# A change to a kernel

A Trainium2 kernel in raw Bass. Each change is traced through the code before it is run; then its result is given, and at the end why.

## The inputs

From the reference program:

~~~python
kernel_name = 'mk_flamingo_gated_d2_seqx_r4_c6ae40'
~~~

The reference program's inputs, by name, type and shape:

~~~text
x: float32 [16, 128, 512]
ctx_512: float32 [16, 128, 128]
g_xattn: float32 [2]
g_ffn: float32 [2]
L0_xattn_Wq: float32 [2048, 512]
L0_xattn_w_kc_q: float32 [16, 128, 384]
L0_xattn_w_kc_kv: float32 [16, 128, 128]
L0_xattn_W_qr: float32 [16, 384, 64]
L0_xattn_W_kr: float32 [16, 128, 64]
L0_xattn_Wo: float32 [512, 2048]
L0_ffn_Wr: float32 [512, 8]
L0_ffn_br: float32 [8]
L0_ffn_W1: float32 [512, 2048]
L0_ffn_b1: float32 [2048]
L0_ffn_W2: float32 [2048, 512]
L0_ffn_b2: float32 [512]
L0_ffn_A1: float32 [8, 16, 512]
L0_ffn_B1: float32 [8, 2048, 16]
L0_ffn_A2: float32 [8, 16, 2048]
L0_ffn_B2: float32 [8, 512, 16]
L1_xattn_Wq: float32 [512, 512]
L1_xattn_Wkv_expand: float32 [1024, 128]
L1_xattn_Wout: float32 [512, 512]
L1_ffn_U: float32 [8, 512, 64]
L1_ffn_V: float32 [8, 64, 512]
L1_ffn_W1: float32 [512, 512]
L1_ffn_b1: float32 [512]
L1_ffn_W2: float32 [512, 8]
L1_ffn_b2: float32 [8]
~~~

## The kernel

This version passes the check below. Parts that the changes do not touch are left out, as marked.

~~~python
from contextlib import ExitStack
import numpy as np
import concourse.bass as bass
from concourse import mybir
ALU = mybir.AluOpType
ACT = mybir.ActivationFunctionType
AX = mybir.AxisListType.X
F32 = mybir.dt.float32
FR = mybir.dt.float32r
BF16 = mybir.dt.bfloat16
U32 = mybir.dt.uint32
NT = 2048
# ... lines 13 to 17 left out
SC3 = float(1.0 / np.sqrt(np.float32(32)))
# ... lines 19 to 21 left out
    def mark(self, key):
        self.n += 1
        assert self.at.setdefault(key, self.n) == self.n, key
        return self.sem, self.by
# ... lines 26 to 34 left out
    def mark(self, key):
        return self.count.mark((self.name, key))
    def __getitem__(self, key):
        return self.count[self.name, key]
class Psum:
    def __init__(self, on_pe, banks):
        self.on_pe, self.banks = on_pe, banks
        self.place, self.before, self.last, self.reader = {}, {}, [None] * 8, {}
# ... lines 43 to 45 left out
    def ap(self, key):
        return self.banks[self.place[key]]
# ... lines 48 to 50 left out
    def fill(self, key):
        return self.on_pe.mark(("full", key))
    def full(self, key):
        return self.on_pe["full", key]
    def drain(self, key, reader):
        self.reader[key] = reader
        return reader.mark(("read", key))
# ... lines 58 to 66 left out
    def then_inc(self, sem, by):
        return self
class Engine:
    def __init__(self, e):
        self.e, self.had = e, {}
    def wait_ge(self, sem, n):
        if self.e is not None and self.had.get(id(sem), 0) < n:
            self.e.wait_ge(sem, n)
            self.had[id(sem)] = n
    def matmul(self, o, w, x, start, stop):
        return self.e.matmul(o, w, x, start=start, stop=stop, skip_group_check=True) if self.e else Nothing()
# ... lines 78 to 81 left out
    def copy(self, o, x):
        return self.e.tensor_copy(o, x) if self.e else Nothing()
# ... lines 84 to 109 left out
    def memset(self, o, v):
        return self.e.memset(o, v) if self.e else Nothing()
    def dma(self, o, x):
        return self.e.dma_start(o, x) if self.e else Nothing()
# ... lines 114 to 117 left out
def build(nc, i, out):
    ctx = ExitStack()
    with ctx:
# ... lines 121 to 129 left out
        on_pe, on_act, on_dve, on_pool = (sig(n) for n in ("on_pe", "on_act", "on_dve", "on_pool"))
        ps = Psum(on_pe, [ctx.enter_context(nc.psum_tensor(f"bank{k}", [128, 512], F32)) for k in range(8)])
        with ExitStack() as st0:
            sb("low", [128, 21120], F32, st0)
# ... lines 134 to 136 left out
        STG = sb("STG", [128, 3456], F32)
# ... lines 138 to 155 left out
        MM = sb("MM", [128, 4, 24], F32)
        mA, mB, mR = MM[:, :, 0:8], MM[:, :, 8:16], MM[:, :, 16:24]
# ... lines 158 to 165 left out
        TM = sb("TM", [128, 4, 512], FR, st12)
        WAB = sb("WAB", [128, 2112], FR, st12)
        SEL = sb("SEL", [128, 4, 128], FR, st12)
        sb("pad2", [128, 64], F32, st12)
        with ExitStack() as st1:
            PT = sb("PT", [128, 2048], FR, st1)
            Pb = sb("Pb", [128, 1024], F32, st1)
            CT = sb("CT", [128, 2048], FR, st1)
# ... lines 174 to 177 left out
            Q = sb("Q", [128, 512], F32, st1)
# ... lines 179 to 196 left out
        KVT, KVL, WKR = ar(30720, 1024), ar(31744, 1024), ar(24576, 2048)
        kvc = MSK[:, 0, :].rearrange("p (b d) -> p b d", b=4)
        tB = MSK[:, 1, :].rearrange("p (b d) -> p b d", b=4)
        GA = [(ar(3072 * p, 512), ar(3072 * p + 512, 512)) for p in range(8)]
        GG = [[(ar(3072 * p + 1024 + 512 * j, 512), ar(3072 * p + 2048 + 512 * j, 512)) for j in range(2)]
# ... lines 202 to 211 left out
        slots = [STG[:, 512 * k:512 * k + 512] for k in range(6)]
        FB = [(ar(2048 * f, 512), ar(2048 * f + 512, 512), ar(2048 * f + 1024, 512), ar(2048 * f + 1536, 512))
# ... lines 214 to 251 left out
            return xt[:, :].rearrange("p (h c t) -> p h c t", h=2, c=4)
        def xh(xt, c, sl=None):
            v = xv(xt)
            return (v[:, 0, c, :], v[:, 1, c, :]) if sl is None else (v[:, 0, c, sl], v[:, 1, c, sl])
        d_ib = sig("d_ib", 16)
        d_id, d_g, d_cs, d_wk, d_kvc, d_sel = (sig(n, 16) for n in ("d_id", "d_g", "d_cs", "d_wk", "d_kvc", "d_sel"))
        d_c2, d_c4 = sig("d_c2", 16), sig("d_c4", 16)
        d_Kq, d_Wr, d_Wq, d_Kc, d_Wo = ([sig(f"{n}{k}", 16) for k in range(2)] for n in ("d_Kq", "d_Wr", "d_Wq", "d_Kc", "d_Wo"))
        d_slot = [sig(f"d_slot{k}", 16) for k in range(6)]
        d_fs = [d_slot[0], d_slot[1], sig("d_a1b", 16), sig("d_a2b", 16)]
        d_ba = sig("d_ba", 16)
        d_xr = [sig(f"d_xr{k}", 16) for k in range(5)]
        t_xr = [sig(f"t_xr{k}", 16) for k in range(5)]
        d_xf = [sig(f"d_xf{k}", 16) for k in range(4)]
        t_xf = [sig(f"t_xf{k}", 16) for k in range(4)]
        d_x4 = [sig(f"d_x4{k}", 16) for k in range(8)]
        t_x4 = [sig(f"t_x4{k}", 16) for k in range(8)]
        t_py, d_pz = sig("t_py", 16), sig("d_pz", 16)
        t_vy = [sig(f"t_vy{k}", 16) for k in range(2)]
        d_vz = [sig(f"d_vz{k}", 16) for k in range(4)]
        t_ly = sig("t_ly", 16)
        t_l4 = [sig(f"t_l4{k}", 16) for k in range(4)]
        t_p3, d_p3 = sig("t_p3", 16), sig("d_p3", 16)
        def kinds(count, names):
            return [Part(count, n) for n in names.split()]
        wo_ok, cu_ok, cm_ok, tl_ok = kinds(on_pe, "wo_ok cu_ok cm_ok tl_ok")
        c_tg, hi_ok, fh_ok, re_ok, al_ex, ex_ok = kinds(on_act, "c_tg hi_ok fh_ok re_ok al_ex ex_ok")
        ve_ok, xn_ok, nb_ok, rc_ok, rx_ok, ms_ok = kinds(on_dve, "ve_ok xn_ok nb_ok rc_ok rx_ok ms_ok")
        xA_ok, TA_ok, TB_ok, s2_ok, s3_ok, t_ok = kinds(on_dve, "xA_ok TA_ok TB_ok s2_ok s3_ok t_ok")
        ms2_ok, tl_ok2, tl_sum, al_in, ix_ok = kinds(on_dve, "ms2_ok tl_ok2 tl_sum al_in ix_ok")
# ... lines 282 to 288 stand in the diff
            xr_at[key] = len(held) % 5
            xr_before[key] = held[-5] if len(held) >= 5 else None
            held.append(key)
        def after1(m):
            return (0, m + 1) if m + 1 < NM else (1, 0)
        def after2(m):
            return (1, m + 1) if m + 1 < NM else (2, 0)
        def after3(m):
            return (2, m + 1) if m + 1 < NM else (3, 0)
        for tb in range(4):
            xr_take("ln", 0, 0, tb)
        for m in range(NM):
            for tb in range(4):
                xr_take("ln", *after1(m), tb)
            for tb in range(4):
                xr_take("fin", 0, m, tb)
        for m in range(NM):
            for tb in range(4):
                xr_take("ln", *after2(m), tb)
            for tb in range(4):
                xr_take("tail", 1, m, tb)
        xr_take("cx", 0)
        xr_take("ln", 2, 1, 0)
        def ln3_tiles(u):
            m, g = divmod(u, 4)
            of = after3(m) if g < 3 else ((2, m + 2) if m + 2 < NM else (3, 0))
            return [(*of, tb) for tb in ((1, 2), (3,), (), (0,))[g]] if u < 15 else []
        for u in range(16):
            for tile in ln3_tiles(u):
                xr_take("ln", *tile)
# ... lines 319 to 385 left out
        fl_ap = [slots[0], slots[1], a1b, a2b]
# ... lines 387 to 404 left out
        w4 = [(kind, c, hi[:, 512 * c:512 * c + 512], lo[:, 512 * c:512 * c + 512], i[name][c])
              for kind, (hi, lo), name in (("E", E4, "W1E"), ("V", V4, "VT"), ("U", U4, "U")) for c in range(4)]
# ... lines 407 to 431 left out
        def tensor(pe):
# ... lines 433 to 438 left out
            def ln_turn(ph, m, tb, bank):
# ... lines 440 to 446 left out
                ins.then_inc(*ps.fill(key))
            def kv_turn(m):
# ... lines 449 to 453 left out
                ins.then_inc(*ps.fill(("kvT", m)))
            def prep_a(p):
# ... lines 456 to 465 left out
                ins.then_inc(*ps.fill(("M", p)))
            def prep_b(p):
# ... lines 468 to 470 left out
                for h in range(2):
# ... lines 472 to 475 left out
                    pe.matmul(k[:, :], kc[:, h, :], wo[:, h, :], True, True).then_inc(*ps.fill(("G", p, h)))
# ... lines 477 to 485 left out
                ins.then_inc(*ps.fill(("A", p)))
            def q1(u):
                m, p = divmod(u, 8)
                hi, lo = GA[p]
# ... lines 490 to 493 left out
                for c in range(4):
                    s = slice(128 * c, 128 * c + 128)
                    ins = mm3(k[:, :], (hi[:, s], lo[:, s]), xh(xt_of(0, m), c), c == 0, c == 3)
                ins.then_inc(*ps.fill(("q", u)))
            def k1(u):
                m, p = divmod(u, 8)
                s = slice(128 * p, 128 * p + 128)
                hi, lo = halves(WKR, 1024)
# ... lines 502 to 504 left out
                pe.wait_ge(*wkr_ok[0])
                mm3(k[:, :], (hi[:, s], lo[:, s]), halves(KVT, 512), True, True).then_inc(*ps.fill(("k", u)))
            def scores1(u):
# ... lines 508 to 512 left out
                for b in range(4):
                    s = slice(128 * b, 128 * b + 128)
                    for j in range(2):
                        ins = pe.matmul(ks[j][:, s], Q[64 * j:64 * j + 64, s], K[64 * j:64 * j + 64, s], True, True)
                        if b == 3:
                            ins.then_inc(*ps.fill(("s", u, j)))
            def turn1(u):
                for half in range(2):
                    k = ps.take(("pt", u, half), ring4.next())
                    pe.wait_ge(*ps.free(("pt", u, half)))
                    pe.wait_ge(*nm_ok[u, half])
# ... lines 524 to 526 left out
                    ins.then_inc(*ps.fill(("pt", u, half)))
            def pv1(u, parts=(0, 1)):
                m, p = divmod(u, 8)
                ring = Ring((4, 5)) if u == NU - 1 else ring4
                hi, lo = halves(KVL, 512)
                v = PT[:, :].rearrange("p (h j t) -> p h j t", h=2, j=2)
                for half in parts:
# ... lines 534 to 536 left out
                    if by_dma(u):
                        pe.wait_ge(*pz_ok[u])
# ... lines 539 to 542 left out
                    for n in range(2):
                        s = slice(128 * (2 * half + n), 128 * (2 * half + n) + 128)
                        ins = mm3(k[:, 256 * n:256 * n + 256].rearrange("p (j t) -> p j t", j=2), (hi[:, s], lo[:, s]),
                                  (v[:, 0, :, s], v[:, 1, :, s]), True, True)
                    ins.then_inc(*ps.fill(key))
            def wo1(u, blocks):
                m, p = divmod(u, 8)
                for b in blocks:
# ... lines 551 to 560 left out
                    if p == 7:
                        ins.then_inc(*ps.fill(("acc", m, b)))
                    elif b % 2:
                        ins.then_inc(*wo_ok.mark((u, half)))
            def router_mm(m, bank):
                k = ps.take(("rl", m), bank)
                pe.wait_ge(*ps.free(("rl", m)))
                pe.wait_ge(*wab_ok[2])
                pe.wait_ge(*xt_ok(1, m))
                for c in range(4):
                    s = slice(136 * c + 128, 136 * c + 136)
                    ins = mm3(k[0:8, :], (WAh[:, s], WAl[:, s]), xh(XT0, c), c == 0, c == 3)
                ins.then_inc(*ps.fill(("rl", m)))
            def router_t1(m, bank):
                k = ps.take(("t1", m), bank)
                pe.wait_ge(*ps.free(("t1", m)))
                for c in range(4):
                    s = slice(136 * c, 136 * c + 128)
                    ins = mm3(k[:, :], (WAh[:, s], WAl[:, s]), xh(XT0, c), c == 0, c == 3)
                ins.then_inc(*ps.fill(("t1", m)))
            def router_turn(m, bank):
                k = ps.take(("rt", m), bank)
                pe.wait_ge(*ps.free(("rt", m)))
                pe.wait_ge(*ps.drained(("rl", m)))
                for tb in range(4):
                    ins = pe.transpose(k[:, 8 * tb:8 * tb + 8], rbc[0:8, 128 * tb:128 * tb + 128], ident[0:8, 0:8])
                ins.then_inc(*ps.fill(("rt", m)))
            def mask_turn(m, bank):
                k = ps.take(("mt", m), bank)
                pe.wait_ge(*ps.free(("mt", m)))
                pe.wait_ge(*ms_ok[m])
                for tb in range(4):
# ... lines 593 to 615 stand in the diff
                k = ps.take(("z1", F), 6 + F % 2)
                pe.wait_ge(*ps.free(("z1", F)))
                pe.wait_ge(*xt_ok(1, F // 16))
                pe.wait_ge(*f_ok[f, 1])
                for c in range(4):
                    s = slice(128 * c, 128 * c + 128)
                    ins = mm3(k[:, :], (h1[:, s], l1[:, s]), xh(XT0, c), c == 0, False)
                if f == 15:
                    ins.then_inc(*tl_ok.mark(("x", F // 16)))
            def stA1(F):
                pe.wait_ge(*ba_ok[F])
                pe.wait_ge(*TA_ok[F // 16])
                mm3(ps.ap(("z1", F))[:, :], (BA[:, F % 3, 0, :], BA[:, F % 3, 1, :]), (TM[:, 0, :], TM[:, 1, :]),
                    False, True).then_inc(*ps.fill(("z1", F)))
            def stB(F):
                k = ps.take(("z2", F), ps.place["z1", F])
                pe.wait_ge(*ps.free(("z2", F)))
                pe.wait_ge(*TB_ok[F // 16])
                mm3(k[:, :], (BA[:, F % 3, 0, :], BA[:, F % 3, 1, :]), (TM[:, 2, :], TM[:, 3, :]),
                    False, True).then_inc(*ps.fill(("z2", F)))
            def stCu(F):
                m, f = divmod(F, 16)
                H = AHf[F % 2]
                A2 = (BA[:, F % 3, 2, :], BA[:, F % 3, 3, :])
                if f == 0:
                    ps.take(("u4", m), 4)
                    ps.take(("u5", m), 5)
                    pe.wait_ge(*ps.free(("u4", m)))
                    pe.wait_ge(*ps.free(("u5", m)))
                pe.wait_ge(*s2_ok[F])
                ins = mm3(ps.banks[4][:, :], A2, (H[0], H[1]), f == 0, f == 15)
                if f == 15:
                    ins.then_inc(*ps.fill(("u4", m)))
                ins = mm3(ps.banks[5][:, :], A2, (H[2], H[3]), f == 0, f == 15)
                ins.then_inc(*(ps.fill(("u5", m)) if f == 15 else cu_ok.mark(F)))
# ... lines 651 to 662 left out
            def tail_mm(m):
                pe.wait_ge(*ms2_ok[m])
                for tb in range(4):
                    s = slice(128 * tb, 128 * tb + 128)
                    mm3(ps.banks[tb][:, :], (AHt[m][0][:, s], AHt[m][1][:, s]), (B2h, B2l),
                        False, True).then_inc(*ps.fill(("acc2", m, tb)))
# ... lines 669 to 723 left out
            def cx_turn(m, ring):
# ... lines 725 to 731 left out
                ins.then_inc(*ps.fill(("cxT", m)))
# ... lines 733 to 775 left out
            def v3(m):
                for b in range(4):
# ... lines 778 to 782 left out
                    mm3(k[:, :], (CXT[:, 0, s], CXT[:, 1, s]), WV, True, True).then_inc(*ps.fill(("v3", m, b)))
            def q3(u, ring):
                m, g = divmod(u, 4)
                hi, lo = G3[g]["Q"]
# ... lines 787 to 790 left out
                for c in range(4):
                    s = slice(128 * c, 128 * c + 128)
                    ins = mm3(k[:, :], (hi[:, s], lo[:, s]), xh(xt_of(2, m), c), c == 0, c == 3)
                ins.then_inc(*ps.fill(("q3", u)))
            def k3(u, ring):
# ... lines 796 to 800 left out
                mm3(k[:, :], G3[g]["K"], (CXT[:, 0, :], CXT[:, 1, :]), True, True).then_inc(*ps.fill(("k3", u)))
            def scores3(u):
# ... lines 803 to 810 left out
                for b in range(4):
                    s = slice(128 * b, 128 * b + 128)
                    for j in range(4):
                        ins = pe.matmul(ks[j][:, s], Q3[32 * j:32 * j + 32, s], K3[32 * j:32 * j + 32, s], False, True)
                        if b == 3:
                            ins.then_inc(*ps.fill(("s3", u, j)))
            def turn3(u, ring):
                for b in (2, 3):
# ... lines 819 to 824 left out
                    ins.then_inc(*ps.fill(("pt3", u, b)))
            def av3(u, ring):
# ... lines 827 to 844 left out
                ins.then_inc(*ps.fill(("av", u)))
            def wo3(m, b):
# ... lines 847 to 854 left out
                ins.then_inc(*ps.fill(("w3", m, b)))
            def h4(m, ebs, ring):
                for eb in ebs:
# ... lines 858 to 864 left out
                    ins.then_inc(*ps.fill(("h4", m, eb)))
            def logits_a(m):
# ... lines 867 to 873 left out
                ins.then_inc(*ps.fill(("lt", m)))
            def logits_b(m):
# ... lines 876 to 880 left out
                ins.then_inc(*ps.fill(("lg", m)))
# ... lines 882 to 923 left out
            def vx4(m, tb):
# ... lines 925 to 930 left out
                ins.then_inc(*ps.fill(("vx", m, tb)))
            def turn4(m, tb):
# ... lines 933 to 937 left out
                ins.then_inc(*ps.fill(("vt", m, tb)))
            def out4(m, tb):
# ... lines 940 to 946 left out
                ins.then_inc(*ps.fill(("o4", m, tb)))
# ... lines 948 to 969 left out
        def scalar(ac):
# ... lines 971 to 1006 left out
            def scores1(u):
                for j in range(2):
# ... lines 1009 to 1012 left out
                    elif j == 0:
                        ac.wait_ge(*wkr_ok[0])
# ... lines 1015 to 1041 left out
                    if u:
                        ac.wait_ge(*ps.full(("pv", u - 1, 1)))
                    hi_of(key, PT[:, 512 * half:512 * half + 512], ps.ap(key)[:, :])
            def w_hi(f):
                for half in range(2):
                    b = fl_buf[f, half]
                    ac.wait_ge(*d_fs[b]["f", f, half])
                    if f >= 9:
                        ac.wait_ge(*ps.full(("acc", 3, 3)))
                    else:
                        ac.wait_ge(*ct_read(24 + (2048 * f + 2047) // 3072, 1))
                    ac.act(FB[f][2 * half], fl_ap[b], ACT.Copy).then_inc(*fh_ok.mark((f, half)))
            def router_mm(m):
                ac.wait_ge(*ps.full(("rl", m)))
                if m:
                    ac.wait_ge(*t_ok[16 * m - 1])
                ac.act(rbc[0:8, :], ps.ap(("rl", m))[0:8, :], ACT.Copy).then_inc(*ps.drain(("rl", m), on_act))
            def router_t1(m):
                ac.wait_ge(*ps.full(("t1", m)))
                if m:
                    ac.wait_ge(*t_ok[16 * m - 1])
                else:
                    ac.wait_ge(*f_ok[5, 1])
                ac.act(a1b, ps.ap(("t1", m))[:, :], ACT.Copy).then_inc(*ps.drain(("t1", m), on_act))
            def router(m):
                ac.wait_ge(*rx_ok[m])
                ac.act(rt[:, :, :], rt[:, :, :], ACT.Exp).then_inc(*re_ok.mark(m))
                ac.wait_ge(*c_mh[1])
                ac.act(tabx[:, 1:2], tabx[:, 0:1], ACT.Gelu_apprx_tanh)
            def mask_turn(m):
# ... lines 1072 to 1077 stand in the diff
                hi_of(("TA", m), TM[:, 0, :], a2b)
                ac.wait_ge(*ps.full(("mS", m)))
                ac.wait_ge(*ps.full(("rt", m)))
                ac.act(rbc, ps.ap(("mS", m))[:, :], ACT.Copy).then_inc(*ps.drain(("mS", m), on_act))
            def masks_b(m):
                ac.wait_ge(*ps.drained(("mB", m)))
                ac.wait_ge(*ps.full(("mR", m)))
                hi_of(("TB", m), TM[:, 2, :], a2b)
            def masks_c(m):
                if m:
                    ac.wait_ge(*ms2_ok[m - 1])
                else:
                    ac.wait_ge(*kvr_ok[3])
                ac.act(MSK[:, 0, :], ps.ap(("mA", m))[:, :], ACT.Copy).then_inc(*ps.drain(("mA", m), on_act))
                ac.act(MSK[:, 1, :], ps.ap(("mR", m))[:, :], ACT.Copy).then_inc(*ps.drain(("mR", m), on_act))
            ac.wait_ge(*d_g[0])
            ac.act(tg[:, :], g4[:, :], ACT.Tanh).then_inc(*c_tg.mark(0))
            for tb in range(4):
                ln_turn(0, 0, tb)
            prep_b(0)
            kv_turn(0)
            for u in range(NU + 3):
                m, p = divmod(u, 8)
                if 3 <= u < NU:
                    split1p(u - 3)
                if 1 <= u <= NU:
                    scores1(u - 1)
                if u < NU:
                    q1(u)
                if 3 <= u < NU:
# ... lines 1108 to 1135 left out
            def gelu1(F):
# ... lines 1137 to 1140 left out
                else:
                    ac.wait_ge(*ps.drained(("mB", F // 16)))
# ... lines 1143 to 1317 left out
        def vector(ve_):
            e = ve_
            def lo_of(key, o, x, hi):
                e.wait_ge(*hi_ok[key])
                return e.tt(o, x, hi.bitcast(F32), ALU.subtract)
# ... lines 1323 to 1347 left out
            def ln_split(ph, m, tb):
                v = xv(xt_of(ph, m))[:, :, :, 128 * tb:128 * tb + 128].rearrange("p h n (j c) -> p h n j c", j=4)
                lo_of(("lnT", ph, m, tb), v[:, 1], xr_ap("ln", ph, m, tb).rearrange("p (j n c) -> p n j c", j=4, n=4),
                      v[:, 0]).then_inc(*lz_ok.mark((ph, m, tb)))
            def ln_turn(ph, m, tb):
                key = "lnT", ph, m, tb
                v = xv(xt_of(ph, m))[:, :, :, 128 * tb:128 * tb + 128]
                lo_of(key, v[:, 1], ps.ap(key)[:, :].rearrange("p (c t) -> p c t", c=4), v[:, 0]).then_inc(*ps.drain(key, on_dve))
            def kv_turn(m):
                key = "kvT", m
                hi, lo = halves(KVT, 512)
                lo_of(key, lo, ps.ap(key)[:, :], hi).then_inc(*ps.drain(key, on_dve))
            def prep_a(p):
# ... lines 1361 to 1363 left out
                e.copy(Msb[:, :], ps.ap(("M", p))[:, 0:128]).then_inc(*ps.drain(("M", p), on_dve))
            def prep_b(p):
                for h in range(2):
                    hi, lo = GG[p][h]
                    lo_of(("G", p, h), lo, ps.ap(("G", p, h))[:, :], hi).then_inc(*ps.drain(("G", p, h), on_dve))
                hi, lo = GA[p]
                lo_of(("A", p), lo, ps.ap(("A", p))[:, :], hi).then_inc(*ps.drain(("A", p), on_dve))
            def largest1(u):
                for j in range(2):
                    S = sm[:, j, :]
                    e.wait_ge(*ps.full(("s", u, j)))
                    if u:
                        e.wait_ge(*nm_ok[u - 1, j])
# ... lines 1377 to 1385 left out
            def k1(u):
# ... lines 1387 to 1389 left out
                e.copy(K[:, :], ps.ap(("k", u))[:, :]).then_inc(*ps.drain(("k", u), on_dve))
            def pv1(u, parts=(0, 1)):
                for half in parts:
                    key = "pv", u, half
                    hi, lo = CT[:, 512 * half:512 * half + 512], CT[:, 1024 + 512 * half:1536 + 512 * half]
                    lo_of(key, lo, ps.ap(key)[:, :], hi).then_inc(*ps.drain(key, on_dve))
            def blocks1(u):
                for j in range(2):
                    e.wait_ge(*nm_ok[u, j])
# ... lines 1399 to 1401 left out
            def split1p(u):
                lo_of(("pz", u), blocks_in(PT[:, 1024:2048]), blocks_out(PZ), blocks_in(PT[:, 0:1024])).then_inc(*pz_ok.mark(u))
            def turn1(u):
                for half in range(2):
                    key = "pt", u, half
                    hi, lo = PT[:, 512 * half:512 * half + 512], PT[:, 1024 + 512 * half:1536 + 512 * half]
                    lo_of(key, lo, ps.ap(key)[:, :], hi).then_inc(*ps.drain(key, on_dve))
# ... lines 1409 to 1438 left out
                for tb in range(4):
                    a = chain(e.max8(m8[:, tb, :], rt[:, tb, :]))
                e.wait_ge(*a)
                for tb in range(4):
                    e.max_index(ix[:, tb, :], m8[:, tb, :], rt[:, tb, :]).then_inc(*ix_ok.mark((m, tb)))
            w1_at = {}
            def router_b(m):
                par = m % 2
                e.wait_ge(*ix_ok[m, 3])
                c = chain(e.copy(rt[:, :, :], ix[:, :, :]))
                r1 = chain(e.recip(S(2), m8[:, :, 0]))
                iob = io8[:, :].unsqueeze(1).to_broadcast([128, 4, 8])
                e.wait_ge(*c)
                e1 = chain(e.tt(mA, iob, bc(rt[:, :, 0], 8), ALU.is_equal))
                e2 = chain(e.tt(mB, iob, bc(rt[:, :, 1], 8), ALU.is_equal))
                e.wait_ge(*r1)
                r = chain(e.tt(S(3), S(2), m8[:, :, 1], ALU.mult))
                e.wait_ge(*e1)
                e1 = chain(e.ts(mA, mA, 2.0, None, ALU.mult, None))
                e.wait_ge(*e2)
                e2 = chain(e.ts(mB, mB, 2.0, None, ALU.mult, None))
                e.wait_ge(*r)
                e.wait_ge(*e2)
                r = chain(e.tt(mR, mB, bc(S(3), 8), ALU.mult))
                e.wait_ge(*r)
                e.tt(mB, mB, mA, ALU.subtract).then_inc(*ms_ok.mark(m))
                q2 = chain(e.tt(w12c[:, par, :], m8[:, :, 0], m8[:, :, 1], ALU.add))
                e.wait_ge(*q2)
                chain(e.ts(w12c[:, par, :], w12c[:, par, :], tg[:, 1:2], None, ALU.mult, None))
# ... lines 1468 to 1474 stand in the diff
                if m:
                    e.wait_ge(*s3_ok[16 * m - 1])
                e.tt(a2b, ps.ap(("mA", m))[:, :], a1b, ALU.mult).then_inc(*xA_ok.mark(m))
                lo_of(("TA", m), TM[:, 1, :], a2b, TM[:, 0, :]).then_inc(*TA_ok.mark(m))
                e.wait_ge(*ps.full(("mB", m)))
                e.wait_ge(*TA_ok[m])
                e.tt(a2b, ps.ap(("mB", m))[:, :], a1b, ALU.mult).then_inc(*ps.drain(("mB", m), on_dve))
            def masks_b(m):
                lo_of(("TB", m), TM[:, 3, :], a2b, TM[:, 2, :]).then_inc(*TB_ok.mark(m))
            ln_pre(0, 0, 0)
            ln_pre(0, 0, 1)
            ln_norm(0, 0, 0)
            ln_pre(0, 0, 2)
            ln_norm(0, 0, 1)
            ln_pre(0, 0, 3)
            ln_norm(0, 0, 2)
            ln_turn(0, 0, 0)
            ln_norm(0, 0, 3)
            ln_turn(0, 0, 1)
            prep_a(0)
            ln_turn(0, 0, 2)
            ln_turn(0, 0, 3)
            prep_b(0)
            kv_turn(0)
            for u in range(NU + 3):
                m, p = divmod(u, 8)
                if u + 1 < 8:
                    prep_a(u + 1)
                if 1 <= u <= NU:
# ... lines 1504 to 1553 left out
            def split1(F):
# ... lines 1555 to 1564 left out
                e.copy(H[0], a1b).then_inc(*on_dve.step())
                e.wait_ge(*on_dve.now())
                e.tt(H[1], a1b, H[0].bitcast(F32), ALU.subtract).then_inc(*on_dve.step())
            def split2(F):
                H = AHf[F % 2]
                e.wait_ge(*ps.drained(("z2", F)))
                e.copy(H[2], a2b).then_inc(*on_dve.step())
                e.wait_ge(*on_dve.now())
                e.tt(H[3], a2b, H[2].bitcast(F32), ALU.subtract).then_inc(*s2_ok.mark(F))
            def mix(F):
                H = AHf[F % 2]
                e.wait_ge(*s2_ok[F])
                e.wait_ge(*ps.drained(("mS", F // 16)))
# ... lines 1578 to 1581 left out
                e.copy(H[4], a2b).then_inc(*on_dve.step())
# ... lines 1583 to 1590 left out
            def tail_a(m):
                e.wait_ge(*ps.full(("u4", m)))
                e.wait_ge(*ps.drained(("mA", m)))
                e.tt(MSK[:, 0, :], MSK[:, 0, :], ps.banks[4][:, :], ALU.mult).then_inc(*ps.drain(("u4", m), on_dve))
                e.wait_ge(*ps.full(("u5", m)))
                e.wait_ge(*ps.drained(("mR", m)))
# ... lines 1597 to 1601 left out
            def tail_c(m):
                lo_of(("tail", m), AHt[m][1], MSK[:, 0, :], AHt[m][0]).then_inc(*ms2_ok.mark(m))
# ... lines 1604 to 1610 left out
            def cx_turn(m):
                lo_of(("cxT", m), CXT[:, 1, :], ps.ap(("cxT", m))[:, :], CXT[:, 0, :]).then_inc(*ps.drain(("cxT", m), on_dve))
# ... lines 1613 to 1649 left out
            def v3(m):
                for b in (0, 2) if m else range(4):
                    e.wait_ge(*ps.full(("v3", m, b)))
                    e.wait_ge(*(ps.full(("av", 4 * m - 1)) if m else ps.full(("acc2", 3, 3))))
                    e.copy(V3[:, b, :], ps.ap(("v3", m, b))[:, :]).then_inc(*ps.drain(("v3", m, b), on_dve))
            def k3(u):
                e.wait_ge(*ps.full(("k3", u)))
                e.wait_ge(*(ps.full(("s3", u - 1, 3)) if u else ms2_ok[3]))
                e.copy(K3[:, :], ps.ap(("k3", u))[:, :]).then_inc(*ps.drain(("k3", u), on_dve))
# ... lines 1659 to 1662 left out
            def seed3(u, j):
                e.wait_ge(*d_ib[1])
                e.wait_ge(*ex_ok["3", u - 1, j])
                e.copy(blocks3(ps.ap(("s3", u - 1, j))), mask3).then_inc(*ps.drain(("s3", u - 1, j), on_dve))
# ... lines 1667 to 1683 left out
            def av3(u):
                m, g = divmod(u, 4)
                OT = OT2[m % 2]
                lo_of(("av", u), OT[:, 1, g, :], ps.ap(("av", u))[:, :], OT[:, 0, g, :]).then_inc(*ps.drain(("av", u), on_dve))
# ... lines 1688 to 1780 left out
            def split4(m, tb):
                lo_of(("vz", m, tb), VT4[:, tb % 2, 512:1024].rearrange("p (n j c) -> p n j c", n=4, j=4),
                      XF[:, tb, :].rearrange("p (j n c) -> p n j c", j=4, n=4),
                      VT4[:, tb % 2, 0:512].rearrange("p (n j c) -> p n j c", n=4, j=4)).then_inc(*vz_ok.mark((m, tb)))
            def turn4(m, tb):
                key = "vt", m, tb
                lo_of(key, VT4[:, tb % 2, 512:1024], ps.ap(key)[:, :], VT4[:, tb % 2, 0:512]).then_inc(*ps.drain(key, on_dve))
# ... lines 1788 to 1850 left out
        def gpsimd(e):
# ... lines 1852 to 1856 left out
            def split(hi, lo, x):
                e.copy(hi, x).then_inc(*on_pool.step())
                e.wait_ge(*on_pool.now())
                return e.tt(lo, x, hi.bitcast(F32), ALU.subtract)
            def kv_rope(m):
                cb = cs[:, 0, :].unsqueeze(1).to_broadcast([128, 4, 128])
                sl = cs[:, 1, 0:64].unsqueeze(1).to_broadcast([128, 4, 64])
                sr = cs[:, 1, 64:128].unsqueeze(1).to_broadcast([128, 4, 64])
                e.wait_ge(*d_kvc[m])
                e.wait_ge(*d_cs[0])
                if m:
                    e.wait_ge(*kvl_ok[m - 1])
                    e.wait_ge(*ps.full(("kvT", m - 1)))
                e.tt(kvr[:, :, :], kvc[:, :, :], cb, ALU.mult).then_inc(*on_pool.step())
                if m:
                    e.wait_ge(*kvr_ok[m - 1])
                e.tt(tB[:, :, 0:64], kvc[:, :, 64:128], sl, ALU.mult).then_inc(*on_pool.step())
                e.tt(tB[:, :, 64:128], kvc[:, :, 0:64], sr, ALU.mult).then_inc(*kvc_rd.mark(m))
                e.wait_ge(*on_pool.now())
                e.wait_ge(*kvc_rd[m])
                e.tt(kvr[:, :, :], kvr[:, :, :], tB[:, :, :], ALU.add).then_inc(*kvr_ok.mark(m))
            def kv_split(m):
                e.wait_ge(*kvr_ok[m])
                if m:
                    e.wait_ge(*ps.full(("pv", 8 * m - 1, 1)))
                split(*halves(KVL, 512), kvr[:, :, :].rearrange("p b d -> p (b d)")).then_inc(*kvl_ok.mark(m))
            def norm1(u):
                for j in range(2):
                    v = Pb[:, 512 * j:512 * j + 512].rearrange("p (h l) -> p h l", h=4)
                    e.wait_ge(*rc_ok[u, j])
# ... lines 1887 to 1893 stand in the diff
                split(WAh[:, 272:544], WAl[:, 272:544], slots[1][:, 0:272]).then_inc(*wab_ok.mark(1))
                e.wait_ge(*d_slot[0]["wab", 2])
                split(B2h, B2l, slots[0]).then_inc(*wab_ok.mark(2))
            def w_split(f, by_act):
                for half in range(2):
                    b = fl_buf[f, half]
                    hi, lo = FB[f][2 * half], FB[f][2 * half + 1]
                    if by_act:
                        e.wait_ge(*fh_ok[f, half])
                        e.tt(lo, fl_ap[b], hi.bitcast(F32), ALU.subtract).then_inc(*f_ok.mark((f, half)))
                    else:
                        e.wait_ge(*d_fs[b]["f", f, half])
                        e.wait_ge(*ct_read(24 + (2048 * f + 2047) // 3072, 1))
                        split(hi, lo, fl_ap[b]).then_inc(*f_ok.mark((f, half)))
            def ba_split(F):
                v = BA[:, F % 3, :, :].rearrange("p (k h) n -> p k h n", k=2)
                e.wait_ge(*d_ba[F, 1])
                if F >= 3:
                    e.wait_ge(*cu_read(F - 3))
                elif F < 2:
                    e.wait_ge(*ps.full(("s", 31, 1)))
                else:
                    e.wait_ge(*kvl_ok[3])
                split(v[:, :, 0, :], v[:, :, 1, :], sBA.rearrange("p (k n) -> p k n", k=2)).then_inc(*ba_ok.mark(F))
            e.memset(mhalf[:, :], -0.5).then_inc(*c_mh.mark(0))
            e.memset(tabx[:, :], 0.0).then_inc(*c_mh.mark(1))
            for tb in range(4):
                rstd_of(0, 0, tb)
            kv_rope(0)
            e.wait_ge(*d_wk[0])
            split(*halves(WKR, 1024), Pb[:, 0:1024]).then_inc(*wkr_ok.mark(0))
            kv_split(0)
            for u in range(NU + 3):
                m, p = divmod(u, 8)
                if 1 <= u <= NU:
                    norm1(u - 1)
                if 3 <= u < NU and (u - 3) % 8 == 7 and (u - 3) // 8 + 1 < NM:
                    kv_split((u - 3) // 8 + 1)
                if u < NU and 2 <= p <= 5:
                    rstd_of(*after1(m), p - 2)
                if u == 8:
                    router_weights()
                if u < NU and p == 6 and m + 1 < NM:
                    kv_rope(m + 1)
# ... lines 1938 to 1943 stand in the diff
                m, f = divmod(F, 16)
                if 9 <= f <= 12:
                    rstd_of(*after2(m), f - 9)
                for n in pc_step.get(F, ()):
                    kind, g, _, w, dst, last = pieces[n]
                    e.wait_ge(*d_slot[n % 2]["p3", n])
                    e.wait_ge(*cm_ok[48 + last])
                    split(*dst, slots[n % 2][:, 0:w]).then_inc(*p3_ok.mark((kind, g)))
                if f != 0 and F + 2 < NF:
                    ba_split(F + 2)
                if f == 15 and F + 3 < NF:
                    ba_split(F + 3)
                if 1 <= F < 8:
                    w_split(F + 8, True)
            for n in pc_rest:
                kind, g, _, w, dst, last = pieces[n]
                e.wait_ge(*d_slot[n % 2]["p3", n])
                e.wait_ge(*cm_ok[48 + last])
                split(*dst, slots[n % 2][:, 0:w]).then_inc(*p3_ok.mark((kind, g)))
            def norm3(u, j):
                v = P3[:, u % 2, 512 * j:512 * j + 512].rearrange("p (h l) -> p h l", h=4)
                e.wait_ge(*rc_ok["3", u, j])
                e.tt(v, v, bc(sm3[:, u % 2, j, 4:8], 128), ALU.mult).then_inc(*nm3_ok.mark((u, j)))
            def ln_norm(ph, m, tb):
                par = (4 * ph + m) % 2
                o = xr_ap("ln", ph, m, tb)
                e.wait_ge(*rs_ok[ph, m, tb])
                e.ts(o, o, mv[:, par, tb, 0:1], rstd[:, par, tb:tb + 1], ALU.subtract,
                     ALU.mult).then_inc(*xp_ok.mark((ph, m, tb)))
            def w4_split(n):
                kind, c, hi, lo, _ = w4[n]
# ... lines 1975 to 1977 left out
                split(hi, lo, slots[n % 4]).then_inc(*w4_ok.mark((kind, c)))
# ... lines 1979 to 1999 left out
        def sync(e):
# ... lines 2001 to 2036 left out
            def p_load(u):
                e.wait_ge(*t_py[u])
                if u:
                    e.wait_ge(*pz_ok[u - 1])
# ... lines 2041 to 2061 left out
            def w_load(f):
                for half, src in enumerate((i["W1L"][f], i["W2"][128 * f:128 * f + 128, :])):
                    b = fl_buf[f, half]
                    old = fl_prev[f, half]
                    if old:
                        e.wait_ge(*f_ok[old])
                    elif b < 2:
                        e.wait_ge(*wab_ok[2 if b == 0 else 1])
                    else:
                        e.wait_ge(*c_sel[0])
                    e.dma(fl_ap[b], src).then_inc(*d_fs[b].mark(("f", f, half)))
            def ba_load(F):
                f = F % 16
                if F:
                    e.wait_ge(*ba_ok[F - 1])
                else:
                    e.wait_ge(*c_sel[0])
# ... lines 2079 to 2083 left out
                ln_load(0, 0, tb)
            prep_a(0)
            e.dma(g4[:, :], i["g4"]).then_inc(*d_g.mark(0))
            kv_load(0)
            e.dma(cs[:, :, :], i["cs"]).then_inc(*d_cs.mark(0))
            prep_b(0)
            e.dma(Pb[:, 0:1024], i["WkrT"]).then_inc(*d_wk.mark(0))
            prep_a(1)
            prep_b(1)
            prep_a(2)
            e.dma(idb[:, :], i["identb"]).then_inc(*d_ib.mark(0))
            e.dma(mkb[:, :], i["maskb"]).then_inc(*d_ib.mark(1))
            prep_b(2)
            prep_a(3)
            prep_b(3)
            prep_a(4)
            ln_load(*after1(0), 0)
            prep_b(4)
            for u in range(NU + 3):
                m, p = divmod(u, 8)
                if u < NU and 4 <= p <= 7:
                    ln_back(*after1(m), p - 4)
                if u < NU and 2 <= p <= 4:
                    for tb in ((0,) if m else (), (1, 2), (3,))[p - 2]:
                        ln_load(*after1(m), tb)
                if 2 <= u < NU:
                    p_load(u - 2)
                if u >= 32:
                    ba_load(u - 32)
# ... lines 2113 to 2119 stand in the diff
                    e.dma(b2b, i["b2b"]).then_inc(*d_c2.mark(3))
                    e.dma(slots[0][:, 0:272], i["WA"][:, 0:272]).then_inc(*d_slot[0].mark(("wab", 0)))
                    e.dma(slots[1][:, 0:272], i["WA"][:, 272:544]).then_inc(*d_slot[1].mark(("wab", 1)))
                    e.wait_ge(*wab_ok[0])
                    e.dma(slots[0], i["B2T"]).then_inc(*d_slot[0].mark(("wab", 2)))
                if u < NU and p == 6 and m + 1 < NM:
                    kv_load(m + 1)
                if u == 2:
                    prep_a(5)
                    prep_b(5)
                if u == 3:
                    prep_a(6)
                if u < NU and 3 <= p <= 6:
                    ln_store(*after1(m), p - 3)
                if 1 <= u < 31:
                    p_store(u - 1)
                if u == 3:
                    prep_b(6)
                if u == 4:
                    prep_a(7)
                if u == 5:
                    prep_b(7)
                if 4 <= u < NU and (u - 4) % 8 == 7:
                    for b in (2, 3):
                        x_store("fin", 0, (u - 4) // 8, b, ("acc", (u - 4) // 8, b))
                if 3 <= u < NU and (u - 3) % 8 == 7:
                    for b in (0, 1):
                        x_store("fin", 0, (u - 3) // 8, b, ("acc", (u - 3) // 8, b))
                if u < NU and p == 7:
# ... lines 2149 to 2154 left out
            for F in range(NF):
# ... lines 2156 to 2161 left out
                for n in pc_step.get(F, ()):
                    e.wait_ge(*(p3_ok[pieces[n - 2][0:2]] if n >= 2 else f_ok[f_last[n]]))
                    e.dma(slots[n % 2][:, 0:pieces[n][3]], pieces[n][2]).then_inc(*d_slot[n % 2].mark(("p3", n)))
# ... lines 2165 to 2177 left out
            for n in pc_rest:
                e.wait_ge(*p3_ok[pieces[n - 2][0:2]])
                e.dma(slots[n % 2][:, 0:pieces[n][3]], pieces[n][2]).then_inc(*d_slot[n % 2].mark(("p3", n)))
# ... lines 2181 to 2220 left out
            for u in range(18):
# ... lines 2222 to 2229 left out
                for n in w4_step.get(u, ()):
# ... lines 2231 to 2236 left out
                    e.dma(slots[n % 4], w4[n][4]).then_inc(*d_slot[n % 4].mark(("w4", n)))
# ... lines 2238 to 2316 left out
        ps.last = [None] * 8
# ... lines 2318 to 2333 left out
def rope_tables():
    inv = (np.float32(1.0) / np.power(np.float32(10000.0), np.arange(0, 128, 2, dtype=np.float32) / np.float32(128)))
    fr = np.arange(128, dtype=np.float32)[:, None] * inv.astype(np.float32)[None, :]
    sin = np.repeat(np.sin(fr), 2, axis=-1).astype(np.float32)
    cos = np.repeat(np.cos(fr), 2, axis=-1).astype(np.float32)
    sin[:, :64] *= -1
    return np.stack([cos, sin], axis=1)
def kernel(**inputs):
# ... lines 2342 to 2344 left out
    I = {k: np.asarray(v) for k, v in inputs.items()}
    C = np.ascontiguousarray
    def rows(v):
        return C(np.broadcast_to(v[None, :], (128, v.shape[0])))
    a = {}
    a["x"] = C(I["x"].reshape(NT, D))
    a["ctx"] = C(I["ctx_512"].reshape(NT, 128))
    a["g4"] = rows(np.stack([I["g_xattn"][0], I["g_ffn"][0], I["g_xattn"][1], I["g_ffn"][1]]))
    a["Wq0"] = C(I["L0_xattn_Wq"].reshape(8, 2, 128, D).transpose(0, 2, 1, 3).reshape(8, 128, 1024))
    a["kcqT"] = C(I["L0_xattn_w_kc_q"].reshape(8, 2, 128, 3, 128).transpose(0, 4, 1, 3, 2).reshape(8, 128, 768))
    a["Wqr"] = C(I["L0_xattn_W_qr"].reshape(8, 2, 3, 128, 64).transpose(0, 3, 1, 2, 4).reshape(8, 128, 384))
    a["kckv"] = C(I["L0_xattn_w_kc_kv"].reshape(8, 2, 128, 128).transpose(0, 2, 1, 3).reshape(8, 128, 256))
    a["WoT"] = C(I["L0_xattn_Wo"].T.reshape(8, 2, 128, D).transpose(0, 2, 1, 3).reshape(8, 128, 1024))
    a["WkrT"] = C(I["L0_xattn_W_kr"].transpose(1, 0, 2).reshape(128, 1024))
    a["W1L"] = C(I["L0_ffn_W1"].reshape(4, 128, 16, 128).transpose(2, 1, 0, 3).reshape(16, 128, 512))
    a["W2"] = C(I["L0_ffn_W2"])
    a["B1T"] = C(I["L0_ffn_B1"].transpose(0, 2, 1).reshape(128, 2048))
    a["A2T"] = C(I["L0_ffn_A2"].transpose(2, 0, 1).reshape(2048, 128))
    a["B2T"] = C(I["L0_ffn_B2"].transpose(0, 2, 1).reshape(128, D))
    wa = np.concatenate([I["L0_ffn_A1"].transpose(2, 0, 1).reshape(D, 128), I["L0_ffn_Wr"]], axis=1)
    a["WA"] = C(wa.reshape(4, 128, 136).transpose(1, 0, 2).reshape(128, 544))
    a["br"] = rows(I["L0_ffn_br"])
    a["b1c"] = C(I["L0_ffn_b1"].reshape(16, 128).T)
    a["b2b"] = rows(I["L0_ffn_b2"])
    a["WqT"] = C(I["L1_xattn_Wq"].T.reshape(4, 128, 4, 128).transpose(2, 1, 0, 3).reshape(4, 128, 512))
    wkv = I["L1_xattn_Wkv_expand"].T
    a["WkT"] = C(wkv[:, :D].reshape(128, 4, 128).transpose(1, 0, 2))
    a["WvT"] = C(wkv[:, D:])
    a["WoutT"] = C(I["L1_xattn_Wout"].T)
    a["W1E"] = C(I["L1_ffn_W1"].reshape(4, 128, 4, 128).transpose(2, 1, 0, 3).reshape(4, 128, 512))
    a["VT"] = C(I["L1_ffn_V"].reshape(512, D).T.reshape(4, 128, 512))
    a["U"] = C(I["L1_ffn_U"].transpose(0, 2, 1).reshape(4, 128, D))
    a["W2E"] = np.zeros((128, 4, 32), np.float32)
    a["W2E"][:, :, 0:8] = I["L1_ffn_W2"].reshape(4, 128, 8).transpose(1, 0, 2)
    a["sel4"] = C(np.tile(np.eye(32, 8, dtype=np.float32), (4, 1)))
    a["b14"] = C(I["L1_ffn_b1"].reshape(4, 128).T)
    a["b24"] = rows(I["L1_ffn_b2"])
    a["ident"] = np.eye(128, dtype=np.float32)
# ... lines 2383 to 2394 stand in the diff
    for name, v in a.items():
        arrays[f"in_{name}_dram"] = v
        aps[name] = nc.dram_tensor(f"in_{name}_dram", v.shape, mybir.dt.from_np(v.dtype), kind="ExternalInput").ap()
    out = nc.dram_tensor("out_0_dram", (NT, D), F32, kind="ExternalOutput").ap()
    build(nc, aps, out)
    r = run_bass_kernel_spmd(nc, [arrays], core_ids=[0])
    return r.results[0]["out_0_dram"].reshape(16, 128, D)
~~~

## The check

Each version is built for the chip and then run in the instruction-level simulator with its race detector on. The run must end, and the outputs must be finite and agree with the reference within bounds. A version can fail by a data race, a semaphore race, a deadlock, NaN or inf, wrong values, a read of memory that it has not written, or a refusal by the build. The simulator fills memory that was never written with NaN and refuses most reads of bytes that still belong to an earlier tile. The race detector takes semaphore waits and drains, with what follows from them, as order. Queue order serves between TensorE's matmuls and transposes, except in the row-tile case below; on another engine it does not order a compute instruction's write after an earlier compute instruction's read, whatever the distance. It also counts as data races, when nothing orders them, two engines on one PSUM bank and 32-partition quadrant, reads included; two matmuls from different row tiles of one tiling mode into one bank and quadrant; and two Pool instructions in which different Q7 cores both read or both write the same 16 partitions, the cores being counted from each operand's start partition. A wait on an engine's compute instruction covers its earlier compute instructions. Most reads of SBUF or PSUM bytes last written under another tensor's name are refused, padding included.

## Change 1, to the kernel above

~~~diff
--- before.py
+++ after.py
@@ -282,7 +282,7 @@
         vy_ok, vz_ok, py_ok, pz_ok, ly_ok, lz_ok = kinds(on_dve, "vy_ok vz_ok py_ok pz_ok ly_ok lz_ok")
         (p3y_ok,) = kinds(on_dve, "p3y_ok")
         c_mh, c_sel, rs_ok, kvc_rd, kvr_ok, kvl_ok = kinds(on_pool, "c_mh c_sel rs_ok kvc_rd kvr_ok kvl_ok")
-        wkr_ok, nm_ok, f_ok, wab_ok, ba_ok = kinds(on_pool, "wkr_ok nm_ok f_ok wab_ok ba_ok")
+        wkr_ok, nm_ok, f_ok, wab_ok, ba_ok, tm_ok = kinds(on_pool, "wkr_ok nm_ok f_ok wab_ok ba_ok tm_ok")
         p3_ok, w4_ok, nm3_ok, xp_ok = kinds(on_pool, "p3_ok w4_ok nm3_ok xp_ok")
         xr_at, xr_before, held = {}, {}, []
         def xr_take(*key):
@@ -593,23 +593,20 @@
                     ins = pe.transpose(k[0:24, 128 * tb:128 * tb + 128], MM[:, tb, :], ident[:, :])
                 ins.then_inc(*ps.fill(("mt", m)))
             def masks_a(m, banks):
-                hi, lo = TM[0:24, 2, :], TM[0:24, 3, :]
+                x = TM[:, 2, :]
                 kA, kB, kS = (ps.take((n, m), b) for n, b in zip(("mA", "mB", "mS"), banks))
                 pe.wait_ge(*ps.free(("mA", m)))
                 pe.wait_ge(*ps.drained(("mt", m)))
                 pe.wait_ge(*c_sel[0])
-                pe.matmul(kA[:, :], SEL[0:24, 0, :], hi, True, True).then_inc(*ps.fill(("mA", m)))
+                pe.matmul(kA[:, :], SEL[:, 0, :], x, True, True).then_inc(*ps.fill(("mA", m)))
                 pe.wait_ge(*ps.free(("mB", m)))
-                pe.matmul(kB[:, :], SEL[0:24, 1, :], hi, True, True).then_inc(*ps.fill(("mB", m)))
+                pe.matmul(kB[:, :], SEL[:, 1, :], x, True, True).then_inc(*ps.fill(("mB", m)))
                 pe.wait_ge(*ps.free(("mS", m)))
-                pe.matmul(kS[:, :], SEL[0:24, 3, :], lo, True, False)
-                pe.matmul(kS[:, :], SEL[0:24, 3, :], hi, False, True).then_inc(*ps.fill(("mS", m)))
+                pe.matmul(kS[:, :], SEL[:, 3, :], x, True, True).then_inc(*ps.fill(("mS", m)))
             def masks_b(m):
-                hi, lo = TM[0:24, 2, :], TM[0:24, 3, :]
                 k = ps.take(("mR", m), ps.place["mB", m])
                 pe.wait_ge(*ps.free(("mR", m)))
-                pe.matmul(k[:, :], SEL[0:24, 2, :], lo, True, False)
-                pe.matmul(k[:, :], SEL[0:24, 2, :], hi, False, True).then_inc(*ps.fill(("mR", m)))
+                pe.matmul(k[:, :], SEL[:, 2, :], TM[:, 2, :], True, True).then_inc(*ps.fill(("mR", m)))
             def stA0(F):
                 f = F % 16
                 h1, l1 = FB[f][0], FB[f][1]
@@ -1072,6 +1069,8 @@
                 ac.wait_ge(*ps.full(("mt", m)))
                 if m:
                     ac.wait_ge(*ps.full(("z2", 16 * m - 1)))
+                else:
+                    ac.wait_ge(*tm_ok[0])
                 hi_of(("mt", m), TM[0:24, 2, :], ps.ap(("mt", m))[0:24, :])
             def masks_a(m):
                 ac.wait_ge(*xA_ok[m])
@@ -1468,7 +1467,7 @@
                 w1_at[m] = chain(e.ts(w1c[:, par, :], m8[:, :, 0], tg[:, 1:2], None, ALU.mult, None))
             def mask_turn(m):
                 key = "mt", m
-                lo_of(key, TM[0:24, 3, :], ps.ap(key)[0:24, :], TM[0:24, 2, :]).then_inc(*ps.drain(key, on_dve))
+                lo_of(key, TM[32:56, 2, :], ps.ap(key)[0:24, :], TM[0:24, 2, :]).then_inc(*ps.drain(key, on_dve))
             def masks_a(m):
                 e.wait_ge(*ps.full(("mA", m)))
                 e.wait_ge(*ps.drained(("t1", m)))
@@ -1887,7 +1886,7 @@
                     e.tt(v, v, bc(sm[:, j, 4:8], 128), ALU.mult).then_inc(*nm_ok.mark((u, j)))
             def router_weights():
                 e.wait_ge(*d_sel[0])
-                e.copy(SEL[0:24, :, :].rearrange("p a n -> p (a n)"), slots[2][0:24, :]).then_inc(*c_sel.mark(0))
+                e.copy(SEL[:, :, :].rearrange("p a n -> p (a n)"), slots[2]).then_inc(*c_sel.mark(0))
                 e.wait_ge(*d_slot[0]["wab", 0])
                 split(WAh[:, 0:272], WAl[:, 0:272], slots[0][:, 0:272]).then_inc(*wab_ok.mark(0))
                 e.wait_ge(*d_slot[1]["wab", 1])
@@ -1938,6 +1937,9 @@
                 if u >= 28:
                     for f in fl_step[u - 1]:
                         w_split(f, u < 32)
+                if u == 31:
+                    e.wait_ge(*pz_ok[29])
+                    e.memset(TM[:, 2, :], 0.0).then_inc(*tm_ok.mark(0))
                 if u >= 32:
                     ba_split(u - 32)
             for F in range(NF):
@@ -2113,7 +2115,7 @@
                 if u == 8:
                     for s in (("A", 7), ("G", 7, 1), ("M", 7)):
                         e.wait_ge(*ps.full(s))
-                    e.dma(slots[2][0:24, :], i["sel"]).then_inc(*d_sel.mark(0))
+                    e.dma(slots[2], i["sel"]).then_inc(*d_sel.mark(0))
                     e.dma(brb[:, :], i["br"]).then_inc(*d_c2.mark(0))
                     e.dma(io8[:, :], i["iota8"]).then_inc(*d_c2.mark(1))
                     e.dma(b1c[:, :], i["b1c"]).then_inc(*d_c2.mark(2))
@@ -2383,12 +2385,13 @@
     a["identb"] = np.eye(128).astype(ml_dtypes.bfloat16)
     a["maskb"] = np.triu(np.full((128, 128), -1e30), 1).astype(ml_dtypes.bfloat16)
     a["cs"] = rope_tables()
-    sel = np.zeros((24, 4, 128), np.float32)
-    for e in range(8):
-        for k in range(3):
-            sel[8 * k + e, k, 16 * e:16 * e + 16] = 1
-        sel[16 + e, 3, :] = 0.5
-    a["sel"] = sel.reshape(24, 512)
+    sel = np.zeros((128, 4, 128), np.float32)
+    for part in (0, 32):
+        for e in range(8):
+            for k in range(3):
+                sel[part + 8 * k + e, k, 16 * e:16 * e + 16] = 1
+            sel[part + 16 + e, 3, :] = 0.5
+    a["sel"] = sel.reshape(128, 512)
     a["iota8"] = rows(np.arange(8, dtype=np.float32))
     nc = bacc.Bacc("TRN2", target_bir_lowering=False, num_devices=1, dynamic_dma_scratch_size=1024)
     arrays, aps = {}, {}
~~~

### Trace

1. The diff, hunk by hunk.
- `tm_ok` is added to the Pool counter's parts.
- PE `masks_a`/`masks_b`: the operands change from `[0:24]` rows of `TM` slots 2 (hi) and 3 (lo) to all 128 rows of slot 2. `mS` and `mR` become one matmul each with start and stop set.
- ACT `mask_turn`: for m = 0 it now waits on `tm_ok[0]`.
- DVE `mask_turn`: lo goes to `TM[32:56, 2, :]`.
- Pool `router_weights`: the copy covers all of `SEL`.
- Pool at u == 31: it waits on `pz_ok[29]`, then memsets `TM[:, 2, :]` to 0.
- Sync: the `sel` DMA fills all of `slots[2]`.
- Host: `sel` becomes 128 x 512, with rows 0..23 repeated at 32..55.

2. Arithmetic. Does one K = 128 matmul give the old sum? Rows 0..23 of `x` hold hi and rows 32..55 hold lo. `sel` has ones at `part + 8k + e` for part 0 and 32, and 0.5 at `part + 16 + e`. So `mS` = 0.5·(hi + lo) over rows 16..23 and 48..55, and `mR` (k = 2) uses the same rows with ones, as the two old matmuls did. `mA` and `mB` used hi only before and now add lo. `mA` comes from is_equal times 2.0 and `mB` is a difference of such values, so both lie in {-2, 0, 2}. Their hi is exact and their lo is 0, so nothing changes.

3. The other rows, 24..31 and 56..127, have all-zero `sel`, but 0·NaN would be NaN. For m = 0 they hold the memset's zeros. For m = 1, `hi_of(("TB", 0), TM[:, 2, :], a2b)` has overwritten all 128 rows since, so they hold hi of `a2b`, a mask times `a1b`, which is finite. Finite times zero is zero. For m = 3 they hold m = 2's values, by the same lines. Having only one memset is enough.

4. Order for m = 0. Pool memset increments `tm_ok[0]`; ACT waits on it, then writes `TM[0:24, 2, :]`; DVE waits in `lo_of` on `hi_ok[("mt", 0)]`, then writes rows 32..55 and increments the drain of `("mt", 0)`. PE waits `ps.drained(("mt", m))` before `mA`. The chain Pool → ACT → DVE → PE is by semaphores, so PE's read of the memset-only rows is ordered too. `masks_b` on PE adds no wait on `ps.drained(("mt", m))`, but the earlier wait on the same PE queue covers it.

5. Order for m = 1. Rows 32..55 of slot 2 were last read by `stB(15)` and by DVE's TB subtraction. ACT waits `ps.full(("z2", 15))`, whose matmuls waited on `TB_ok[0]`, and DVE follows through `hi_ok`. Both the older read and the older write lie behind. At the far end, ACT `masks_b` waits `ps.full(("mR", m))` before overwriting slot 2. `mR` is the last mask matmul on PE, and matmuls complete in program order, so no mask read remains. Slot 3 is now written only by the TB subtraction, so losing its earlier lo write leaves no reader behind.

6. Operand legality of the shifted write. `lo_of` reads PSUM rows 0..23 and `TM` rows 0..23 and writes from partition 32. It has one PSUM and one SBUF input, so the hang condition of the Trainium skill's VectorE page, two SBUF inputs starting in different quadrants, is not met. A different output quadrant only makes the instruction held. Rows 32..55 stay inside quadrant 1. In and out do not overlap.

7. PE tiles. The operands start at partition 0 with K = 128 and M = 128, a full-array matmul; output is 512 fp32, one bank. `mS` with start and stop in one instruction clears and overwrites its own bank, and `mR` reuses `mB`'s bank after `ps.free`. No second group opens there. The removed matmuls carried no increments.

8. The `sel` load. `slots[2]` is `STG[:, 1024:1536]`. The three `ps.full` waits before it, for `A`, `G` and `M` of p = 7, are unchanged. Do rows 24..127 have a reader that rows 0..23 lack? The prep arrays seen in `kernel` (`Wq0`, `kcqT`, `Wqr`, `kckv`, `WoT`) are 128 rows tall, so prep matmuls read whole columns and the waits close for all rows alike. Which slots prep uses is in left-out lines. The Pool copy waits `d_sel[0]` and then fills `SEL` under its own name, and PE waits `c_sel[0]`. Both host and DMA shapes are [128, 512].

9. Why `pz_ok[29]`? `PZ`'s definition is left out. `p_load` runs u - 2 = 0..29 and `pz_ok` is marked after DVE's subtraction, which follows ACT's hi through `hi_ok`. If `PZ` lies in `TM`, `pz_ok[29]` follows the last load and both its readers, so the memset comes after them all. `p_store` runs 0..29, so 29 is the last index.

10. Deadlock? The printed ACT loop runs `split1p(u - 3)` for u < 32, reaching 28; index 29 must be in left-out lines, since sync loads it at u = 31 and PE's `pv1` waits `pz_ok[u]` under `by_dma(u)`. Pool at u = 31 has done `norm1(30)`; `norm1(31)` comes after the memset. Load 29 needs store 29, which needs `nm_ok[29]`, given at Pool's u = 30. The natural place for split 29 is u = 32, where `largest1(31)` asks for `nm_ok[30]`, already given. So nothing printed makes split 29 depend on Pool work after the memset. `w_split` at u = 31 comes before the new wait. `ba_split(0)` follows it, but `ba_load(0)` is queued after load 29.

11. Pool neighbours and the memset itself. Earlier Pool writes go to `Pb`, `FB` and `SEL`, not to slot 2, and all operands start at partition 0, so each core keeps its own rows. The memset writes a float32r view, while the other printed memsets are on `mhalf` and `tabx`. The Trainium skill does not say whether a float32r memset is accepted, so a refusal stays a small risk.

12. Weighing. No certain fault was found. The riskiest new access is the Pool memset of `TM[:, 2, :]` against earlier contents and ACT's write; `e.wait_ge(*pz_ok[29])` and `ac.wait_ge(*tm_ok[0])` close its two sides. Left over are left-out aliasing, where split 29 is placed, and the memset's dtype. The forecast is that the version passes.

Verdict before the run: it passes the check (chance of passing: 70 in 100).

### Result

The version was refused by the build.

~~~text
AssertionError: memset: ap has dtype dt.float32r, which MEMSET cannot write (the compiler back end fails NEFF generation with NCC_IXCG864, an ISA check); memset a float32 bitcast of the access pattern instead, ap.bitcast(dt.float32), which fills it with the constant's float32 bits (a float32r matmul truncates the low 12 mantissa bits of whatever the tile holds)
  line 2330, in build: @block.gpsimd
  line 2332, in _: gpsimd(Engine(e))
  line 1942, in gpsimd: e.memset(TM[:, 2, :], 0.0).then_inc(*tm_ok.mark(0))
  line 111, in memset: return self.e.memset(o, v) if self.e else Nothing()
~~~

## Trying a fix

The build refuses the Pool line `e.memset(TM[:, 2, :], 0.0)`, reached through `memset` of `Engine`: its access pattern has dtype float32r, which MEMSET cannot write. Steps 11 and 12 named this dtype as a risk left open. `TM` is declared `FR`, while the kernel's other printed memsets, of `mhalf` and `tabx`, passed the build before the change. Change 1 added the line at u == 31, so the change alone set the refusal off. The repair can supply the same bytes of zero through a float32 view of the same slot. The message offers a bitcast, and `lo_of` already uses `bitcast(F32)` on float32r operands. Zero has no low mantissa bits to lose, so float32 zeros serve the later matmuls. The call is the right place: changing `TM` to `F32` would change every matmul operand taken from it. The change adds no other memset.

~~~diff
--- before.py
+++ after.py
@@ -1940,5 +1940,5 @@
                 if u == 31:
                     e.wait_ge(*pz_ok[29])
-                    e.memset(TM[:, 2, :], 0.0).then_inc(*tm_ok.mark(0))
+                    e.memset(TM[:, 2, :].bitcast(F32), 0.0).then_inc(*tm_ok.mark(0))
                 if u >= 32:
                     ba_split(u - 32)
~~~

The bitcast keeps address, shape and count and gives MEMSET a float32 pattern, so this refusal goes. The build stopped before simulation, so later faults may show: float32 bytes read by a float32r matmul could be refused as unrounded, the left-out aliasing of `TM` may leave a reader or writer unordered with the memset, and the wait on `pz_ok[29]` may close a cycle. Zeros are exact in both dtypes, and the printed order looks closed, so a pass is likelier. Chance of passing: 68 in 100.

The patched version passed the check.

The run confirms that the refusal came from the operand's dtype alone and that the refused line hid no second fault the check can see; the patched version was not run on a chip. The patch cures the fault: the same zeros are written under the same wait and increment, with no order added and no part of the change given up.

## Why change 1 failed

The deciding rule comes from the builder's message: a memset may not write an access pattern of that dtype, whatever the constant. It is tested while `build` traces the Pool block, so the simulator never starts.

The kernel before the change was safe because its printed writes to `TM` come from `hi_of` and `lo_of`, none of them a memset. The declarations of `mhalf` and `tabx` are not printed.

On a chip. The build refuses this version, so no program exists and nothing reaches a chip.

The trace in hindsight. Step 11 reached the deciding line but left it open: "a refusal stays a small risk". Step 12 ranked it as a leftover and forecast a pass. The printed code did show that the operand was float32r, and that this was the only printed memset on a tensor whose declaration is printed with that dtype. It also showed the habit of bitcasting, as in `hi.bitcast(F32)` where the hi halves are read. That was ground for a larger doubt, not proof of a refusal.

Step 6 checked the shifted DVE write for legality by partitions, and the patched version passes with that write. The arithmetic and ordering of steps 2 to 5 are likewise borne out by that pass, as far as the check goes. So is the guess of step 10 that the new wait closes no cycle. Step 11's list of earlier Pool writes is incomplete: the printed Pool code also writes, among others, `kvr`, `KVL` and the `WAh` and `WAl` halves, though none of these is slot 2 by name.

To carry over. When a change adds a memset, look up the dtype of the tile at its declaration: a float32r access pattern is refused by the build whatever the constant, and a float32 bitcast of it is accepted and writes the constant's float32 bits, here zeros.
